# A change to a kernel

A Trainium2 kernel in raw Bass. Each change is traced through the code before it is run; then its result is given, and at the end why.

## The inputs

From the reference program:

~~~python
kernel_name = 'mk_conv_attn_hybrid_d2_conv_nchw512_r4_58bc52'
~~~

The reference program's inputs, by name, type and shape:

~~~text
x: float32 [16, 128, 32, 32]
L0_conv_W1: float32 [8, 8, 16]
L0_conv_W2: float32 [8, 16, 8]
L0_conv_M1: float32 [8, 8]
L0_conv_M2: float32 [8, 8]
L1_attn_W_qkv: float32 [128, 512]
L1_attn_W_out: float32 [256, 128]
L1_attn_b_out: float32 [128]
L1_ffn_w1: float32 [8, 128, 256]
L1_ffn_b1: float32 [8, 256]
L1_ffn_w2: float32 [8, 256, 128]
L1_ffn_b2: float32 [8, 128]
L1_ffn_wg: float32 [128, 8]
L1_ffn_bg: float32 [8]
~~~

## The kernel

This version passes the check below. Parts that the changes do not touch are left out, as marked.

~~~python
from contextlib import ExitStack
import numpy as np
import concourse.bass as bass
from concourse import mybir
F32 = mybir.dt.float32
BF16 = mybir.dt.bfloat16
F32R = mybir.dt.float32r
ALU = mybir.AluOpType
ACT = mybir.ActivationFunctionType
AX = mybir.AxisListType
P = 128
IMAGES = 16
SIDE = 32
TOK = SIDE * SIDE
TILES = TOK // P
BANK = 512
HALVES = TOK // BANK
HEADS, DH = 8, 16
GROUP = 4
# ... lines 20 to 24 left out
EXPERTS, FF = 8, 256
FT = FF // P
SLICES = EXPERTS * FT
# ... lines 28 to 31 left out
PAIRS = len(Q_PARTS)
SHIFT_ROW = PAIRS * DH
STACK = SHIFT_ROW + 3
STEPS = HEADS * TILES
QUADS = GROUPS * TILES
GROUP_ROWS = GROUP * TILES
FFN_STEPS = HALVES * SLICES
WIDES = HALVES * EXPERTS
AHEAD = 3
HID_BUFS, PART_BUFS, WIDE_BUFS = 5, 3, 3
ROWS_INC = PAIRS * 16
STACK_INC = 2 * 16
# ... lines 44 to 68 stand in the diff
    def basis(freq):
        r = np.cos(np.pi * freq * (np.arange(SIDE) + 0.5) / SIDE) / np.sqrt(SIDE)
# ... lines 71 to 73 left out
    for i, (u, v) in enumerate(zip(DCT_X, DCT_Y)):
# ... lines 75 to 94 left out
def build(nc, a, out):
    nc.disable_value_cache = True
    with ExitStack() as ctx:
        def sb(name, shape, dt=F32):
            return ctx.enter_context(nc.sbuf_tensor(name, shape, dt))
        def sem(name):
            return ctx.enter_context(nc.semaphore(name))
# ... lines 102 to 125 left out
        minus_half = sb("minus_half", [P, IMAGES])
        zero = sb("zero", [P, 1])
# ... lines 128 to 131 left out
        slope = sb("slope", [P, IMAGES])
        offset = sb("offset", [P, IMAGES])
# ... lines 134 to 140 stand in the diff
        q_parts = sb("q_parts", [P, 3, TOK], BF16)
        k_parts = sb("k_parts", [P, 3, TOK], BF16)
        rest = sb("rest", [P, TOK])
        on_ch = rest
        q_stack = sb("q_stack", [STACK, HEADS, TOK], BF16)
        k_stack = sb("k_stack", [STACK, HEADS, TOK], BF16)
        v_aug = sb("v_aug", [P, TILES, HEADS, 32])
        z = sb("z", [P, TILES, P])
        half_max = sb("half_max", [P, HALVES, STEPS])
        row_max = sb("row_max", [P, STEPS])
        max_parts = sb("max_parts", [GROUP_ROWS, 3, P], BF16)
        max_rest = sb("max_rest", [GROUP_ROWS, P])
        o_sb = (rest[:, :], k_parts[:, 0:2, :].rearrange("p a b -> p (a b)").bitcast(F32))
# ... lines 154 to 180 left out
        ps = ctx.enter_context(nc.psum_tensor("ps", [P, 8, BANK], F32))
        SIDE_A, SIDE_B, O_BANKS = 4, 6, 6
# ... lines 183 to 191 left out
        setup_pool = sem("setup_pool")
        setup_chain = sem("setup_chain")
        setup_done = sem("setup_done")
# ... lines 195 to 197 left out
        x_next_in = sem("x_next_in")
        x_now_in = sem("x_now_in")
        x1_done = sem("x1_done")
        res_done = sem("res_done")
# ... lines 202 to 207 stand in the diff
        norm_done = sem("norm_done")
        n2_high = sem("n2_high")
# ... lines 210 to 212 left out
        q_high = sem("q_high")
        k_high = sem("k_high")
        qk_split = sem("qk_split")
        dve_split = sem("dve_split")
        rows_out = sem("rows_out")
# ... lines 218 to 220 left out
        full_ready = sem("full_ready")
        max_done = sem("max_done")
# ... lines 223 to 228 left out
        exp_done = sem("exp_done")
        value_done = sem("value_done")
        half_done = sem("half_done")
        o_copied = sem("o_copied")
# ... lines 233 to 265 left out
        def flat(lo):
            return ps[:, lo:lo + 2, :].rearrange("p a b -> p (a b)")
        def tiles(lo):
            return ps[:, lo:lo + 2, :].rearrange("p a (b c) -> p (a b) c", c=P)
        block = ctx.enter_context(nc.Block())
        @block.sync
        def _(sp):
# ... lines 273 to 291 left out
            def load_stacks(g):
                for p in range(2):
                    heads = slice(g * GROUP + 2 * p, g * GROUP + 2 * p + 2)
                    for stack, rows in ((q_stack, q_rows), (k_stack, k_rows)):
                        by_row = rows.rearrange("s (d h) t -> (s d) h t", h=HEADS)
                        sp.dma_start(stack[0:SHIFT_ROW, heads, :], by_row[:, heads, :]).then_inc(stack_in[2 * g + p], 16)
# ... lines 298 to 303 left out
            sp.wait_ge(rows_out, ROWS_INC)
# ... lines 305 to 309 left out
            def image(i, nxt, prep):
# ... lines 311 to 318 left out
                if nxt:
                    sp.wait_ge(rows_out, written)
# ... lines 321 to 333 left out
            sp.wait_ge(rows_out, IMAGES * ROWS_INC)
        @block.gpsimd
        def _(pool):
            pool.memset(minus_half[:, :], -0.5).then_inc(setup_pool, 1)
# ... lines 338 to 351 stand in the diff
                                   hid_high[m % PART_BUFS].bitcast(F32), ALU.subtract).then_inc(low_done, 1)
            def experts(i, j, ffn, nxt, prep):
# ... lines 354 to 356 left out
                for m in range(FFN_STEPS):
                    if i is not None and m == AT_ROOT2:
# ... lines 359 to 364 stand in the diff
                    if ffn:
# ... lines 366 to 373 stand in the diff
            experts(IMAGES - 2, IMAGES - 3, True, True, False)
            experts(IMAGES - 1, IMAGES - 2, True, False, False)
            experts(None, IMAGES - 1, True, False, False)
        @block.tensor
        def _(pe):
            def small(bank, rows, cols, lhs_t, rhs):
                return pe.matmul(ps[0:rows, bank, 0:cols], lhs_t, rhs, start=True, stop=True)
# ... lines 381 to 405 left out
            def turn_x(k):
                pe.wait_ge(x1_done, k + 1)
                for t in range(TILES):
                    mm = pe.transpose(tiles(SIDE_A)[:, t, :], x_in[:, 0, t * P:(t + 1) * P], ident[:, :])
                mm.then_inc(turned[0], 1)
            def turn_back_n1(k):
                pe.wait_ge(tok_done[0], k + 1)
# ... lines 413 to 415 left out
            def project(k, w, lo, ready):
                pe.wait_ge(norm_done, k + 1)
                for c in range(HALVES):
                    mm = pe.matmul(ps[:, lo + c, :], w[:, :], norm_ch[:, c * BANK:(c + 1) * BANK], start=True, stop=True)
                mm.then_inc(ready, 1)
            def values_and_z(k, r):
                if r:
                    pe.wait_ge(vz_done, k * 4 + 2)
                for t in range(4 * r, 4 * r + 4):
                    mm = pe.matmul(ps[:, SIDE_A + t // 2 % 2, (t % 2) * 2 * P:(t % 2 + 1) * 2 * P],
# ... lines 426 to 441 stand in the diff
                          start=True, stop=True).then_inc(max_turned, 1)
            def turn_back_n2(j):
                pe.wait_ge(tok_done[1], j + 1)
                for t in range(TILES):
                    mm = pe.transpose(tiles(SIDE_A)[:, t, :], norm_tok[:, 1, t, :], ident[:, :])
# ... lines 447 to 472 left out
            def values(i, u, c):
                g, t = divmod(u, TILES)
                if u == TILES:
                    pe.wait_ge(o_copied, i * 4 + c + 1)
# ... lines 477 to 479 left out
                if t == TILES - 1:
                    mm.then_inc(half_done, 1)
                elif c == HALVES - 1:
                    mm.then_inc(value_done, 1)
            def values_at(i, s):
                u, r = divmod(s - GROUP + 1, GROUP)
                if u >= 0 and r in VALUES_AT:
                    values(i, u, VALUES_AT.index(r))
            def attention(i, j, ffn, nxt):
                pe.wait_ge(vz_done, i * 4 + 4)
                scores(i, 0)
                scores(i, 1)
                for s in range(STEPS):
# ... lines 493 to 500 stand in the diff
                        pe.wait_ge(max_split, i * 2 + 2)
                        turn_back_n2(j)
                    if ffn and s == AT_LOGITS:
                        gate_logits(j)
                    if ffn and s == AT_GATES:
                        turn_gates(j)
                    if nxt and s == AT_FIRST:
# ... lines 508 to 518 stand in the diff
                if g == 0:
                    pe.wait_ge(o_copied, i * 4 + 4)
                else:
                    pe.wait_ge(o_scaled, i * 2 + 1)
                for t in range(TILES):
                    mm = pe.transpose(tiles(SIDE_B)[:, t, :], o_sb[g][:, t * P:(t + 1) * P], ident[:, :])
# ... lines 525 to 543 left out
            def turn_t2(i):
# ... lines 545 to 547 left out
                mm.then_inc(turned[1], 1)
# ... lines 549 to 552 left out
            def first(j, m):
                c, n = divmod(m, SLICES)
                if m >= 2:
                    pe.wait_ge(hidden_done, j * FFN_STEPS + m - 1)
                at = slice(c * BANK, (c + 1) * BANK)
                three_passes(m % 2, w_in, n, n2[:, 0, at], n2[:, 1, at], True, True).then_inc(hidden_ready, 1)
            def second(j, m):
                c, n = divmod(m, SLICES)
                pe.wait_ge(low_done, j * FFN_STEPS + m + 1)
# ... lines 562 to 569 left out
            def biases(j, c):
                if c:
                    pe.wait_ge(result_done, j * HALVES + 1)
                pe.matmul(ps[:, YB, :], bias_rows[:, :], gate_t[:, c * BANK:(c + 1) * BANK], start=True, stop=False)
            def experts(i, j, ffn, nxt, prep):
                if ffn:
# ... lines 576 to 578 left out
                    first(j, 1)
                    wide(j, 1)
# ... lines 581 to 600 stand in the diff
                        if m == AT_BACK_O:
                            turn_back_o(i)
# ... lines 603 to 605 left out
                        if m == AT_OUT:
# ... lines 607 to 609 left out
                    if nxt and m == AT_VZ[0]:
                        pe.wait_ge(max_done, i * 2 * STEPS + 2 * STEPS + 2 * (MAX_AFTER_PREP - 1) + 2)
# ... lines 612 to 614 left out
                    if prep:
# ... lines 616 to 622 left out
                        if m == AT_K:
                            pe.wait_ge(tok_done[1], i + 1)
                            project(i + 2, wk, SIDE_B, k_ready)
                    if ffn:
                        if m % 2 == 0 and m // 2 + 2 < WIDES:
                            wide(j, m // 2 + 2)
                        if m + AHEAD < FFN_STEPS:
                            first(j, m + AHEAD)
                        if m == SLICES:
                            biases(j, 1)
                        second(j, m)
                if ffn and i is not None:
                    pe.wait_ge(result_done, i * HALVES)
                if prep:
                    pe.wait_ge(qk_split, i * 2 + 6)
                if nxt and not prep:
                    pe.wait_ge(tok_done[1], i + 1)
            pe.wait_ge(setup_done, 1)
            pe.wait_ge(setup_pool, 3)
            turn_x(0)
            turn_back_n1(0)
            project(0, wq, SIDE_A, q_ready)
            project(0, wk, SIDE_B, k_ready)
            pe.wait_ge(qk_split, 1)
# ... lines 647 to 651 left out
            project(1, wq, SIDE_A, q_ready)
            pe.wait_ge(qk_split, 2)
            project(1, wk, SIDE_B, k_ready)
# ... lines 655 to 665 stand in the diff
                attention(i, i - 1, True, True)
                experts(i, i - 1, True, True, True)
# ... lines 668 to 676 left out
        def _(act):
            with act.Fori(0, IMAGES // 2) as i:
                for j in range(2):
                    act.wait_ge(stats_done, i * 2 + j)
                    act.dma_start(x_in[:, j, :], a["x"][i * 2 + j]).then_inc(x_setup_in, 16)
            act.wait_ge(stats_done, IMAGES)
            act.dma_start(x_in[:, 0, :], a["x"][0]).then_inc(x_next_in, 16)
            act.wait_ge(setup_pe, 6)
            act.activation(se[0:SPLITS, 10, :], ps[0:SPLITS, 5, 0:IMAGES], ACT.Exp, scale=-1.0).then_inc(setup_act, 1)
# ... lines 686 to 691 stand in the diff
            def high_part(k, lo, ready, parts, done):
                act.wait_ge(ready, k + 1)
                act.activation(parts[:, 0, :], flat(lo), ACT.Copy).then_inc(done, 1)
            def vz_out(k, r):
                for b in range(2 * r, 2 * r + 2):
# ... lines 697 to 700 left out
                    for t in range(2):
                        last = act.activation(z[:, 2 * b + t, :], pair[:, t, P:2 * P], ACT.Copy,
                                              scale=decay_norm[:, 2 * b + t:2 * b + t + 1])
                    last.then_inc(vz_done, 1)
            def n2_high_out(j):
                act.wait_ge(back[1], j + 1)
                act.activation(n2[:, 0, :], flat(SIDE_A), ACT.Copy).then_inc(n2_high, 1)
# ... lines 708 to 710 left out
            def gates_out(j):
                act.wait_ge(gates_turned, j + 1)
                both = ps[0:3 * EXPERTS, SIDE_A:SIDE_A + 2, :].rearrange("p a b -> p (a b)")
                act.activation(gate_t[:, :], both, ACT.Copy).then_inc(gates_copied, 1)
                act.activation(gate_t_bf[:, :], both, ACT.Copy).then_inc(gates_copied, 1)
            def attention(i, j, ffn, prep):
                if prep:
                    act.wait_ge(turned[0], i + 2)
                    act.dma_start(x_in[:, 0, :], a["x"][i + 2]).then_inc(x_next_in, 16)
                for s in range(STEPS):
                    u, r = divmod(s, GROUP)
                    if s == AT_LOAD:
                        if ffn:
                            act.wait_ge(t2_copied, i)
                        act.dma_start(x_in[:, 1, :], a["x"][i]).then_inc(x_now_in, 16)
                    if ffn and s == AT_BACK2 + 2:
# ... lines 727 to 731 left out
                    act.wait_ge(score_ready, i * STEPS + s + 1)
                    if u >= 2 and r == 0:
                        if u - 2 < TILES - 1:
                            act.wait_ge(value_done, i * VALUES_INC + u - 1)
                        elif u - 2 == TILES - 1:
                            act.wait_ge(half_done, i * 4 + 2)
                        else:
# ... lines 739 to 744 stand in the diff
                    act.wait_ge(hidden_used, j * FFN_STEPS + m - PART_BUFS + 1)
                act.activation(hid_high[m % PART_BUFS], hidden[m % HID_BUFS], ACT.Copy).then_inc(high_done, 1)
            def wide_out(j, w):
                act.wait_ge(wide_ready, j * WIDES + w + 1)
                if w >= WIDE_BUFS:
                    act.wait_ge(hidden_done, j * FFN_STEPS + FT * (w - WIDE_BUFS + 1))
                act.activation(gate_wide[w % WIDE_BUFS], ps[:, CB, :], ACT.Copy).then_inc(wide_done, 1)
            def store(j, c):
# ... lines 753 to 769 stand in the diff
                        if m == AT_Q:
                            act.wait_ge(rows_out, i * ROWS_INC + 2 * ROWS_INC)
                            high_part(i + 2, SIDE_A, q_ready, q_parts, q_high)
                        if m == AT_K:
                            high_part(i + 2, SIDE_B, k_ready, k_parts, k_high)
                    if ffn:
                        if m % 2 == 0 and m // 2 + 2 < WIDES:
                            wide_out(j, m // 2 + 2)
                        if m + AHEAD < FFN_STEPS:
                            high_hidden(j, m + AHEAD)
                        if m == SLICES + 1:
# ... lines 781 to 787 stand in the diff
                high_part(k, SIDE_A, q_ready, q_parts, q_high)
                high_part(k, SIDE_B, k_ready, k_parts, k_high)
                if k == 0:
                    act.wait_ge(turned[0], 1)
                    act.dma_start(x_in[:, 0, :], a["x"][1]).then_inc(x_next_in, 16)
                    vz_out(0, 0)
                    vz_out(0, 1)
            attention(0, None, False, True)
            experts(0, None, False, True, True)
# ... lines 797 to 809 left out
        def _(dve):
            dve.wait_ge(const_in, CONST_INC)
            dve.tensor_copy(pick_bf[:, :], picks).then_inc(dot_done, 1)
            with dve.Fori(0, IMAGES // 2) as i:
                for j in range(2):
                    dve.wait_ge(x_setup_in, (i * 2 + j + 1) * 16)
                    dve.wait_ge(stats_done, i * 2 + j)
                    for c in range(HALVES):
                        last = dve.bn_stats(stat13[:, j, 6 * c:6 * c + 6], x_in[:, j, c * BANK:(c + 1) * BANK])
                    last.then_inc(bn_done, 1)
# ... lines 820 to 826 left out
            for n in range(IMAGES):
                last = dve.bn_aggr(moments[:, n, :], stats[:, n, 0:12])
            last.then_inc(aggr_done, 1)
# ... lines 830 to 838 left out
            link(dve.tensor_copy(offset[:, :], ps[:, 0, 0:IMAGES]))
            link(dve.tensor_tensor(se[:, 1, :], se[:, 0, :], offset[:, :], ALU.subtract))
            link(dve.tensor_tensor(se[:, 1, :], se[:, 1, :], se[:, 1, :], ALU.mult))
            dve.tensor_tensor(se[:, 2, :], se[:, 1, :], moments[:, :, 1], ALU.add).then_inc(setup_dve, 1)
            dve.wait_ge(setup_pe, 2)
            dve.tensor_scalar(se[:, 3, :], ps[:, 1, 0:IMAGES], 1e-5, None, ALU.add).then_inc(setup_dve, 1)
# ... lines 845 to 851 stand in the diff
            dve.wait_ge(setup_pe, 5)
            dve.tensor_scalar(se[0:SPLITS, 7, :], ps[0:SPLITS, 3, 0:IMAGES], 0.0, None, ALU.max).then_inc(setup_dve, 1)
            dve.tensor_scalar(se[0:SPLITS * HID, 8, :], ps[0:SPLITS * HID, 4, 0:IMAGES], 0.0, None,
                              ALU.max).then_inc(setup_dve, 1)
            dve.wait_ge(setup_act, 1)
            link(dve.tensor_scalar(se[0:SPLITS, 10, :], se[0:SPLITS, 10, :], 1.0, None, ALU.add))
# ... lines 858 to 867 left out
            dve.tensor_copy(wvz[:, P:2 * P], ps[:, 0, 0:P]).then_inc(setup_dve, 1)
            dve.wait_ge(setup_pe, 10)
            for r in range(3):
                last = dve.tensor_tensor(bias3[:, r, :], b2_t[:, :], ps[:, 1, 0:EXPERTS], ALU.add)
            last.then_inc(setup_dve, 1)
            link(dve.tensor_scalar(neg_b1[:, :], b1[:, :], -1.0, None, ALU.mult))
# ... lines 874 to 887 stand in the diff
                dve.wait_ge(turned[j], k + 1)
                for t in range(TILES):
                    last = dve.bn_stats(norm6[:, j, t, :], tiles(lo)[:, t, :])
                last.then_inc(bn_taken[j], 1)
# ... lines 892 to 895 left out
                dve.tensor_tensor(v[:, 2, :], s_even, s_odd, ALU.add).then_inc(norm_step[j], 1)
                dve.wait_ge(norm_step[j], base + 1)
                dve.tensor_scalar(v[:, 3, :], v[:, 0, :], 0.5, None, ALU.mult)
                dve.tensor_tensor(v[:, 4, :], v[:, 1, :], v[:, 1, :], ALU.mult).then_inc(norm_step[j], 1)
                dve.wait_ge(norm_step[j], base + 2)
                dve.scalar_tensor_tensor(v[:, 5, :], v[:, 4, :], P / 4.0, v[:, 2, :], ALU.mult,
# ... lines 902 to 913 stand in the diff
                if not (n == 0 and isinstance(k, int) and k == 0):
                    dve.wait_ge(qk_split, k * 2 + n)
# ... lines 916 to 923 stand in the diff
                    dve.tensor_reduce(half_max[:, c, n:n + 1], ps[:, SIDE_A + c, :], AX.X, ALU.max).then_inc(max_done, 1)
            def shift(k, g):
                at = slice(g * GROUP_ROWS, (g + 1) * GROUP_ROWS)
                turn = k * 2 + g
                dve.wait_ge(max_done, k * 2 * STEPS + (g + 1) * STEPS)
# ... lines 929 to 933 left out
                dve.tensor_scalar(max_parts[:, 0, :], turned_max, -1.0, None, ALU.mult).then_inc(max_step, 1)
                dve.wait_ge(max_step, turn * MAX_CHAIN + 1)
                dve.scalar_tensor_tensor(max_rest[:, :], turned_max, -1.0, max_parts[:, 0, :], ALU.mult,
                                         ALU.subtract).then_inc(max_step, 1)
                dve.wait_ge(max_step, turn * MAX_CHAIN + 2)
                dve.tensor_copy(max_parts[:, 1, :], max_rest[:, :]).then_inc(max_step, 1)
                dve.wait_ge(max_step, turn * MAX_CHAIN + 3)
                dve.tensor_tensor(max_parts[:, 2, :], max_rest[:, :], max_parts[:, 1, :],
                                  ALU.subtract).then_inc(max_split, 1)
            def n2_low_out(j):
                dve.wait_ge(n2_high, j + 1)
                dve.tensor_tensor(n2[:, 1, :], flat(SIDE_A), n2[:, 0, :].bitcast(F32), ALU.subtract).then_inc(n2_done, 1)
            def choose(j):
                dve.wait_ge(logits_ready, j + 1)
                steps = [0]
                def then(ins, go=True):
                    steps[0] += 1
                    ins.then_inc(gate_step, 1)
                    if go:
                        dve.wait_ge(gate_step, j * GATE_CHAIN + steps[0])
# ... lines 954 to 972 left out
                dve.tensor_tensor(gate_v[:, 2, :], gap, best, ALU.subtract).then_inc(gap_done, 1)
# ... lines 974 to 979 left out
                then(dve.tensor_tensor(by_expert(gate[:, 7, :]), by_expert(gate[:, 5, :]), wide(gate_v[:, 6, :]), ALU.mult))
                then(dve.tensor_tensor(gate[:, 0, :], gate[:, 6, :], gate[:, 7, :], ALU.add))
                for r in range(2):
                    then(dve.tensor_copy(gate_bf[:, :], gate[:, r, :]))
                    then(dve.tensor_copy(gate3[:, :, r, :], by_expert(gate_bf[:, :])), go=False)
# ... lines 985 to 1012 stand in the diff
                dve.reciprocal(o_recip[:, g, :, :], by_head[:, :, :, DH]).then_inc(recip_done, 1)
                dve.wait_ge(recip_done, i * 2 + g + 1)
                dve.tensor_tensor(on_tok.rearrange("p t (h d) -> p t h d", d=DH)[:, :, g * GROUP:(g + 1) * GROUP, :],
                                  by_head[:, :, :, 0:DH],
                                  o_recip[:, g, :, :].unsqueeze(3).broadcast_to([P, TILES, GROUP, DH]),
                                  ALU.mult).then_inc(o_scaled, 1)
            def add_attention(i):
                dve.wait_ge(attn_ready, i + 1)
                dve.wait_ge(res_done, i + 1)
                dve.scalar_tensor_tensor(t2_next, flat(SIDE_B), b_out[:, 0:1], x_in[:, 1, :], ALU.add,
                                         ALU.add).then_inc(t2_done, 1)
            def activate(j, m):
                n, w = m % SLICES, m // FT
                dve.wait_ge(hidden_ready, j * FFN_STEPS + m + 1)
                dve.wait_ge(wide_done, j * WIDES + w + 1)
                if m >= HID_BUFS:
                    dve.wait_ge(low_done, j * FFN_STEPS + m - HID_BUFS + 1)
                dve.scalar_tensor_tensor(hidden[m % HID_BUFS], ps[:, m % 2, :], neg_b1[:, n:n + 1],
                                         gate_wide[w % WIDE_BUFS], ALU.max, ALU.mult).then_inc(hidden_done, 1)
            def result(j, c):
                at = slice(c * BANK, (c + 1) * BANK)
                dve.wait_ge(hidden_used, j * FFN_STEPS + (c + 1) * SLICES)
                dve.wait_ge(t2_copied, j + 1)
                dve.tensor_tensor(t2[:, at], t2[:, at], ps[:, YB, :], ALU.add).then_inc(result_done, 1)
            def experts(i, j, ffn, nxt, prep):
                if ffn:
                    for m in range(AHEAD):
                        activate(j, m)
# ... lines 1041 to 1071 stand in the diff
                            split(i + 2, 1, SIDE_B, k_high, k_parts)
                    if ffn and m + AHEAD < FFN_STEPS:
                        activate(j, m + AHEAD)
# ... lines 1075 to 1083 stand in the diff
                view = raw.rearrange("p (n c) -> p n c", c=P)
                link(dve.tensor_copy(w[:, 0, :, :], view))
                link(dve.tensor_tensor(w[:, 1, :, :], view, w[:, 0, :, :].bitcast(F32), ALU.subtract))
            dve.sem_inc(setup_done, 1)
# ... lines 1088 to 1094 stand in the diff
            with dve.Fori(1, IMAGES - 2) as i:
                attention(i, i - 1, True, True)
# ... lines 1097 to 1140 left out
~~~

## The check

Each version is built for the chip and then run in the instruction-level simulator with its race detector on. The run must end, and the outputs must be finite and agree with the reference within bounds. A version can fail by a data race, a semaphore race, a deadlock, NaN or inf, wrong values, a read of memory that it has not written, or a refusal by the build. The simulator fills memory that was never written with NaN and refuses most reads of bytes that still belong to an earlier tile.

## Change 1, to the kernel above

~~~diff
--- before.py
+++ after.py
@@ -44,25 +44,28 @@
 SHIFT_INC = 3 * 16
 STORE_INC = HALVES * 16
 VALUES_INC = QUADS - GROUPS
-NORM_CHAIN, SPLIT_CHAIN, MAX_CHAIN, GATE_CHAIN = 4, 2, 3, 24
-MAX_SECOND = tuple(range(44, 64))
-AT_SHIFT2 = 20
-AT_BACK2, AT_LOGITS, AT_GATES = 22, 24, 32
+NORM_CHAIN, ROOT_CHAIN, SPLIT_CHAIN, MAX_CHAIN, GATE_CHAIN = 4, 2, 2, 3, 24
+MAX_EARLY = 44
+MAX_SECOND = dict(zip([s for s in range(25) if s % 5 != 4], range(MAX_EARLY, STEPS)))
+MAX_FIRST = dict(zip([s for s in range(37, STEPS) if s % 5 != 4], range(GROUP_ROWS)))
+MAX_TAIL = len(MAX_FIRST)
+AT_SHIFT1 = GROUP_ROWS - MAX_TAIL
+MAX_AFTER_PREP = 33
+MAX_BESIDE = {m: MAX_TAIL + m for m in range(AT_SHIFT1)}
+MAX_BESIDE.update(zip([AT_SHIFT1 + 1] + list(range(FFN_STEPS - MAX_EARLY + MAX_AFTER_PREP, FFN_STEPS)),
+                      range(GROUP_ROWS, MAX_EARLY)))
+AT_FIRST = min(MAX_FIRST)
+AT_SHIFT2 = 25
+AT_BACK2, AT_LOGITS, AT_GATES = 27, 29, 36
 GAP_LAG = 4
 AT_COPY_O = (33, 35)
 VALUES_AT = (0, 2)
 AT_LOAD = 12
-AT_FIRST, IN_SCORES = 38, 25
-MAX_TAIL = {m: IN_SCORES + m for m in range(GROUP_ROWS - IN_SCORES)}
-AT_SHIFT1 = 7
-MAX_AFTER_PREP = 34
-MAX_EARLY = {8: (32,), 9: (33,)}
-MAX_EARLY.update({22 + k: (MAX_AFTER_PREP + k,) for k in range(10)})
 AT_TURN_O, AT_BACK_O = (1, 3), 5
 DECAY_TILES = {6: (0, 1), 7: (2, 3), 8: (4, 5), 9: (6, 7)}
-AT_OUT, AT_RESIDUAL, AT_TURN_T2, AT_ROOT2, AT_NORM2 = 10, 4, 12, 13, 16
-AT_VZ = (10, 12)
-AT_AFFINE, AT_TURN_X, AT_ROOT1, AT_NORM1, AT_BACK1, AT_Q, AT_K = 6, 14, 15, 18, 19, 20, 21
+AT_OUT, AT_RESIDUAL, AT_TURN_T2, AT_ROOT2, AT_NORM2 = 10, 4, 12, 13, 15
+AT_VZ = (14, 15)
+AT_AFFINE, AT_TURN_X, AT_ROOT1, AT_NORM1, AT_BACK1, AT_Q, AT_K = 6, 16, 17, 19, 20, 21, 22
 DCT_X = (0, 0, 1, -1, 0, 3, 0, 2)
 DCT_Y = (0, 1, 0, -1, 3, 0, 2, 0)
 def shape_constants():
@@ -134,7 +137,7 @@
         x_in = sb("x_in", [P, 2, TOK])
         norm6 = sb("norm6", [P, 2, TILES, 6])
         norm_v = sb("norm_v", [P, 2, 7, TILES])
-        norm_rs = sb("norm_rs", [P, 2, TILES])
+        norm_rs = sb("norm_rs", [P, 2, 3, TILES])
         norm_tok = sb("norm_tok", [P, 2, TILES, P])
         on_tok = norm_tok[:, 0, :, :]
         norm_ch = sb("norm_ch", [P, TOK])
@@ -202,6 +205,7 @@
         turned = [sem(f"turned{k}") for k in (1, 2)]
         bn_taken = [sem(f"bn_taken{k}") for k in (1, 2)]
         norm_step = [sem(f"norm_step{k}") for k in (1, 2)]
+        root_step = [sem(f"root_step{k}") for k in (1, 2)]
         rs_done = [sem(f"rs_done{k}") for k in (1, 2)]
         tok_done = [sem(f"tok_done{k}") for k in (1, 2)]
         back = [sem(f"back{k}") for k in (1, 2)]
@@ -338,14 +342,23 @@
             pool.memset(v_aug[:, :, :, :], 0.0).then_inc(setup_pool, 1)
             pool.wait_ge(setup_pool, 2)
             pool.memset(v_aug[:, :, :, DH:DH + 1], 1.0).then_inc(setup_pool, 1)
-            pool.memset(zero[:, :], 0.0)
-            pool.wait_ge(setup_pool, 3)
+            pool.memset(zero[:, :], 0.0).then_inc(setup_pool, 1)
+            pool.wait_ge(setup_pool, 4)
             pool.wait_ge(setup_dve, 3)
             pool.tensor_tensor(se[:, 4, :], se[:, 3, :], minus_half[:, :], ALU.pow).then_inc(setup_pool, 1)
             def reciprocal_root(k, j):
                 pool.wait_ge(norm_step[j], (k + 1) * NORM_CHAIN)
-                pool.tensor_tensor(norm_rs[:, j, :], norm_v[:, j, 6, :], minus_half[:, 0:TILES],
-                                   ALU.pow).then_inc(rs_done[j], 1)
+                pool.tensor_tensor(norm_rs[:, j, 0, :], norm_v[:, j, 6, :], minus_half[:, 0:TILES],
+                                   ALU.pow).then_inc(root_step[j], 1)
+                pool.wait_ge(root_step[j], k * ROOT_CHAIN + 1)
+                pool.tensor_tensor(norm_rs[:, j, 1, :], norm_v[:, j, 3, :], norm_rs[:, j, 0, :],
+                                   ALU.mult).then_inc(root_step[j], 1)
+                pool.wait_ge(root_step[j], k * ROOT_CHAIN + 2)
+                pool.tensor_tensor(norm_rs[:, j, 2, :], zero[:, :].broadcast_to([P, TILES]), norm_rs[:, j, 1, :],
+                                   ALU.subtract).then_inc(rs_done[j], 1)
+            def split(k, n, parts):
+                pool.wait_ge(dve_split, (k * 2 + n + 1) * SPLIT_CHAIN)
+                pool.tensor_tensor(parts[:, 2, :], rest[:, :], parts[:, 1, :], ALU.subtract).then_inc(qk_split, 1)
             def low_part(j, m):
                 pool.wait_ge(high_done, j * FFN_STEPS + m + 1)
                 pool.tensor_tensor(hid_low[m % PART_BUFS], hidden[m % HID_BUFS],
@@ -359,6 +372,10 @@
                         reciprocal_root(i, 1)
                     if prep and m == AT_ROOT1:
                         reciprocal_root(i + 2, 0)
+                    if prep and m == AT_Q:
+                        split(i + 2, 0, q_parts)
+                    if prep and m == AT_K:
+                        split(i + 2, 1, k_parts)
                     if ffn and m + AHEAD < FFN_STEPS:
                         low_part(j, m + AHEAD)
                 if i is not None:
@@ -366,8 +383,10 @@
                         pool.wait_ge(stored, i * STORE_INC)
                     pool.wait_ge(t2_done, i + 1)
                     pool.tensor_tensor(t2[:, :], t2_next, zero[:, :].broadcast_to([P, TOK]), ALU.add).then_inc(t2_copied, 1)
-            reciprocal_root(0, 0)
-            reciprocal_root(1, 0)
+            for k in range(2):
+                reciprocal_root(k, 0)
+                split(k, 0, q_parts)
+                split(k, 1, k_parts)
             experts(0, None, False, True, True)
             with pool.Fori(1, IMAGES - 2) as i:
                 experts(i, i - 1, True, True, True)
@@ -426,16 +445,15 @@
                                    norm_ch[:, t * P:(t + 1) * P], wvz[:, :], start=True, stop=True)
                     if t % 2:
                         mm.then_inc(vz_ready, 1)
-            def full_scores(k, n):
+            def full_scores(k, n, c):
                 h, t = divmod(n, TILES)
-                if n % (2 * TILES) == 0:
+                if n % (2 * TILES) == 0 and c == 0:
                     pe.wait_ge(stack_in[h // 2], k * STACK_INC + STACK_INC)
-                for c in range(HALVES):
-                    if n > 0:
-                        pe.wait_ge(max_done, k * 2 * STEPS + 2 * n - 1 + c)
-                    pe.matmul(ps[:, SIDE_A + c, :], q_stack[0:SHIFT_ROW, h, t * P:(t + 1) * P],
-                              k_stack[0:SHIFT_ROW, h, c * BANK:(c + 1) * BANK], start=True,
-                              stop=True).then_inc(full_ready, 1)
+                if n > 0:
+                    pe.wait_ge(max_done, k * 2 * STEPS + 2 * n - 1 + c)
+                pe.matmul(ps[:, SIDE_A + c, :], q_stack[0:SHIFT_ROW, h, t * P:(t + 1) * P],
+                          k_stack[0:SHIFT_ROW, h, c * BANK:(c + 1) * BANK], start=True,
+                          stop=True).then_inc(full_ready, 1)
             def turn_maxima(k, g):
                 pe.wait_ge(max_joined, k * 2 + g + 1)
                 pe.matmul(ps[0:GROUP_ROWS, SIDE_A, 0:P], row_max[:, g * GROUP_ROWS:(g + 1) * GROUP_ROWS], ident[:, :],
@@ -493,8 +511,6 @@
                     if s + 2 < STEPS:
                         pe.wait_ge(exp_done, i * STEPS + s + 1)
                         scores(i, s + 2)
-                    if s < len(MAX_SECOND):
-                        full_scores(i, MAX_SECOND[s])
                     if s == AT_SHIFT2:
                         turn_maxima(i, 1)
                     if ffn and s == AT_BACK2:
@@ -508,11 +524,15 @@
                         pe.wait_ge(max_split, i * 2 + 2)
                         if ffn:
                             pe.wait_ge(gates_copied, j * 2 + 2)
-                    if nxt and AT_FIRST <= s < AT_FIRST + IN_SCORES:
-                        full_scores(i + 1, s - AT_FIRST)
-                    if s == STEPS - 1:
-                        pe.wait_ge(exp_done, i * STEPS + STEPS)
-                    values_at(i, s)
+                    for c in range(HALVES):
+                        if s in MAX_SECOND:
+                            full_scores(i, MAX_SECOND[s], c)
+                        if nxt and s in MAX_FIRST:
+                            full_scores(i + 1, MAX_FIRST[s], c)
+                        if c == 0:
+                            if s == STEPS - 1:
+                                pe.wait_ge(exp_done, i * STEPS + STEPS)
+                            values_at(i, s)
                 for s in range(STEPS, STEPS + GROUP - 1):
                     values_at(i, s)
             def turn_o(i, g):
@@ -581,20 +601,19 @@
                     first(j, 2)
                     biases(j, 0)
                 for m in range(FFN_STEPS):
-                    if nxt and m in MAX_TAIL:
-                        full_scores(i + 1, MAX_TAIL[m])
                     if nxt and m == AT_SHIFT1:
                         turn_maxima(i + 1, 0)
-                    if nxt and m in MAX_EARLY:
-                        if MAX_EARLY[m][0] == GROUP_ROWS:
+                    if nxt and m in MAX_BESIDE:
+                        n = MAX_BESIDE[m]
+                        if n == GROUP_ROWS:
                             pe.wait_ge(max_split, i * 2 + 3)
-                        if MAX_EARLY[m][0] == MAX_AFTER_PREP:
+                        if n == MAX_AFTER_PREP:
                             if prep:
                                 pe.wait_ge(qk_split, i * 2 + 5)
                             else:
                                 pe.wait_ge(vz_done, i * 4 + 8)
-                        for n in MAX_EARLY[m]:
-                            full_scores(i + 1, n)
+                        for c in range(HALVES):
+                            full_scores(i + 1, n, c)
                     if i is not None:
                         if m in AT_TURN_O:
                             turn_o(i, AT_TURN_O.index(m))
@@ -655,11 +674,13 @@
             pe.wait_ge(qk_split, 4)
             pe.wait_ge(setup_done, 2)
             for n in range(GROUP_ROWS):
-                full_scores(0, n)
+                for c in range(HALVES):
+                    full_scores(0, n, c)
             turn_maxima(0, 0)
             pe.wait_ge(max_split, 1)
-            for n in range(GROUP_ROWS, MAX_SECOND[0]):
-                full_scores(0, n)
+            for n in range(GROUP_ROWS, MAX_EARLY):
+                for c in range(HALVES):
+                    full_scores(0, n, c)
             attention(0, None, False, True)
             experts(0, None, False, True, True)
             with pe.Fori(1, IMAGES - 2) as i:
@@ -686,6 +707,20 @@
             act.wait_ge(setup_pe, 7)
             act.activation(se[:, 11, :], ps[:, 6, 0:IMAGES], ACT.Exp, scale=-1.0).then_inc(setup_act, 1)
             act.wait_ge(setup_pool, 3)
+            def affine(k):
+                act.wait_ge(x_next_in, (k + 1) * 16)
+                act.activation(x_in[:, 0, :], x_in[:, 0, :], ACT.Identity, scale=slope[:, bass.ds(k, 1)],
+                               bias=offset[:, bass.ds(k, 1)]).then_inc(x1_done, 1)
+            def residual(i):
+                act.wait_ge(x_now_in, (i + 1) * 16)
+                act.activation(x_in[:, 1, :], x_in[:, 1, :], ACT.Identity, scale=slope[:, bass.ds(i, 1)],
+                               bias=offset[:, bass.ds(i, 1)]).then_inc(res_done, 1)
+            def normalise(k, j, lo):
+                act.wait_ge(rs_done[j], k + 1)
+                for t in range(TILES):
+                    last = act.activation(norm_tok[:, j, t, :], tiles(lo)[:, t, :], ACT.Identity,
+                                          scale=norm_rs[:, j, 0, t:t + 1], bias=norm_rs[:, j, 2, t:t + 1])
+                last.then_inc(tok_done[j], 1)
             def norm_out(k):
                 act.wait_ge(back[0], k + 1)
                 act.activation(norm_ch[:, :], flat(SIDE_A), ACT.Copy).then_inc(norm_done, 1)
@@ -739,6 +774,10 @@
                             act.wait_ge(value_done, i * VALUES_INC + u - 2)
                     act.activation(probs[:, u % 2, r, :], flat(2 * (s % 2)), ACT.Exp,
                                    scale=DH ** -0.5).then_inc(exp_done, 1)
+            def copy_o(i, c, nxt):
+                act.wait_ge(half_done, i * 4 + 2 + c + 1)
+                act.wait_ge(rows_out, i * ROWS_INC + (2 if nxt else 1) * ROWS_INC)
+                act.activation(o_sb[1][:, c * BANK:(c + 1) * BANK], ps[:, O_BANKS + c, :], ACT.Copy).then_inc(o_copied, 1)
             def high_hidden(j, m):
                 act.wait_ge(hidden_done, j * FFN_STEPS + m + 1)
                 if m >= PART_BUFS:
@@ -753,17 +792,28 @@
                 act.wait_ge(result_done, j * HALVES + c + 1)
                 act.dma_start(out[j, :, c * BANK:(c + 1) * BANK], t2[:, c * BANK:(c + 1) * BANK]).then_inc(stored, 16)
             def experts(i, j, ffn, nxt, prep):
+                if i is not None:
+                    copy_o(i, 0, nxt)
+                    copy_o(i, 1, nxt)
                 if ffn:
                     wide_out(j, 0)
                     wide_out(j, 1)
                     for m in range(AHEAD):
                         high_hidden(j, m)
                 for m in range(FFN_STEPS):
+                    if i is not None and m == AT_RESIDUAL:
+                        residual(i)
+                    if prep and m == AT_AFFINE:
+                        affine(i + 2)
                     if i is not None and m == AT_BACK_O:
                         act.wait_ge(on_back, i + 1)
                         act.activation(on_ch[:, :], flat(SIDE_B), ACT.Copy).then_inc(on_done, 1)
                     if nxt and m in AT_VZ:
                         vz_out(i + 1, AT_VZ.index(m))
+                    if i is not None and m == AT_NORM2:
+                        normalise(i, 1, SIDE_B)
+                    if prep and m == AT_NORM1:
+                        normalise(i + 2, 0, SIDE_A)
                     if prep:
                         if m == AT_BACK1:
                             norm_out(i + 2)
@@ -781,7 +831,10 @@
                             store(j, 0)
                 if ffn:
                     store(j, 1)
+            act.wait_ge(setup_done, 1)
             for k in range(2):
+                affine(k)
+                normalise(k, 0, SIDE_A)
                 norm_out(k)
                 if k:
                     act.wait_ge(rows_out, ROWS_INC)
@@ -845,7 +898,7 @@
             dve.wait_ge(setup_dve, 3)
             link(dve.tensor_scalar(se[:, 1, :], offset[:, :], dct_sum[:, 0:1], None, ALU.mult))
             link(dve.tensor_tensor(se[:, 1, :], stats[:, :, 12], se[:, 1, :], ALU.subtract))
-            dve.wait_ge(setup_pool, 4)
+            dve.wait_ge(setup_pool, 5)
             dve.tensor_tensor(se[:, 5, :], se[:, 1, :], se[:, 4, :], ALU.mult).then_inc(setup_dve, 1)
             dve.wait_ge(setup_pe, 3)
             dve.tensor_copy(se[0:SPLITS, 6, :], ps[0:SPLITS, 2, 0:IMAGES]).then_inc(setup_dve, 1)
@@ -874,14 +927,6 @@
             dve.wait_ge(setup_pe, 11)
             link(dve.tensor_copy(bias_rows[:, :], ps[0:3 * EXPERTS, 2, 0:P]))
             dve.sem_inc(setup_done, 1)
-            def affine(k):
-                dve.wait_ge(x_next_in, (k + 1) * 16)
-                dve.tensor_scalar(x_in[:, 0, :], x_in[:, 0, :], slope[:, bass.ds(k, 1)], offset[:, bass.ds(k, 1)],
-                                  ALU.mult, ALU.add).then_inc(x1_done, 1)
-            def residual(i):
-                dve.wait_ge(x_now_in, (i + 1) * 16)
-                dve.tensor_scalar(x_in[:, 1, :], x_in[:, 1, :], slope[:, bass.ds(i, 1)], offset[:, bass.ds(i, 1)],
-                                  ALU.mult, ALU.add).then_inc(res_done, 1)
             def moments_of(k, j, lo):
                 v = norm_v[:, j]
                 base = k * NORM_CHAIN
@@ -902,12 +947,6 @@
                                          ALU.add).then_inc(norm_step[j], 1)
                 dve.wait_ge(norm_step[j], base + 3)
                 dve.tensor_scalar(v[:, 6, :], v[:, 5, :], 1.0 / P, 1e-5, ALU.mult, ALU.add).then_inc(norm_step[j], 1)
-            def normalise(k, j, lo):
-                dve.wait_ge(rs_done[j], k + 1)
-                for t in range(TILES):
-                    last = dve.tensor_scalar(norm_tok[:, j, t, :], tiles(lo)[:, t, :], norm_v[:, j, 3, t:t + 1],
-                                             norm_rs[:, j, t:t + 1], ALU.subtract, ALU.mult)
-                last.then_inc(tok_done[j], 1)
             def split(k, n, lo, high, parts):
                 base = (k * 2 + n) * SPLIT_CHAIN
                 dve.wait_ge(high, k + 1)
@@ -916,8 +955,6 @@
                 dve.tensor_tensor(rest[:, :], flat(lo), parts[:, 0, :], ALU.subtract).then_inc(dve_split, 1)
                 dve.wait_ge(dve_split, base + 1)
                 dve.tensor_copy(parts[:, 1, :], rest[:, :]).then_inc(dve_split, 1)
-                dve.wait_ge(dve_split, base + 2)
-                dve.tensor_tensor(parts[:, 2, :], rest[:, :], parts[:, 1, :], ALU.subtract).then_inc(qk_split, 1)
             def maximum(k, n):
                 for c in range(HALVES):
                     dve.wait_ge(full_ready, k * 2 * STEPS + 2 * n + c + 1)
@@ -985,28 +1022,25 @@
                     then(dve.tensor_tensor(gate[:, r + 1, :], gate[:, r, :], gate_bf[:, :], ALU.subtract))
                 dve.tensor_copy(gate3[:, :, 2, :], by_expert(gate[:, 2, :])).then_inc(gates_done, 1)
                 assert steps[0] == GATE_CHAIN, steps[0]
-            def copy_o(i, g, c):
-                dve.wait_ge(half_done, i * 4 + 2 * g + c + 1)
-                dve.tensor_copy(o_sb[g][:, c * BANK:(c + 1) * BANK], ps[:, O_BANKS + c, :]).then_inc(o_copied, 1)
+            def copy_o(i, c):
+                dve.wait_ge(half_done, i * 4 + c + 1)
+                dve.tensor_copy(o_sb[0][:, c * BANK:(c + 1) * BANK], ps[:, O_BANKS + c, :]).then_inc(o_copied, 1)
             def attention(i, j, ffn, nxt):
                 for s in range(STEPS):
                     if s == AT_COPY_O[0]:
-                        copy_o(i, 0, 0)
+                        copy_o(i, 0)
                     if s == AT_COPY_O[1]:
-                        copy_o(i, 0, 1)
-                    if s < len(MAX_SECOND):
-                        maximum(i, MAX_SECOND[s])
+                        copy_o(i, 1)
                     if s == AT_SHIFT2:
                         shift(i, 1)
                     if ffn and s == AT_BACK2:
                         n2_low_out(j)
                     if ffn and s == AT_LOGITS:
                         choose(j)
-                    if nxt and AT_FIRST <= s < AT_FIRST + IN_SCORES:
-                        maximum(i + 1, s - AT_FIRST)
-                dve.wait_ge(rows_out, i * ROWS_INC + 2 * ROWS_INC if nxt else i * ROWS_INC + ROWS_INC)
-                copy_o(i, 1, 0)
-                copy_o(i, 1, 1)
+                    if s in MAX_SECOND:
+                        maximum(i, MAX_SECOND[s])
+                    if nxt and s in MAX_FIRST:
+                        maximum(i + 1, MAX_FIRST[s])
             def scale_o(i, g):
                 by_head = tiles(SIDE_B).rearrange("p t (r w) -> p t r w", w=32)
                 dve.wait_ge(o_turned, i * 2 + g + 1)
@@ -1041,31 +1075,20 @@
                 for m in range(FFN_STEPS):
                     if ffn and m == SLICES:
                         result(j, 0)
-                    if nxt and m in MAX_TAIL:
-                        maximum(i + 1, MAX_TAIL[m])
                     if nxt and m == AT_SHIFT1:
                         shift(i + 1, 0)
-                    if nxt and m in MAX_EARLY:
-                        for n in MAX_EARLY[m]:
-                            maximum(i + 1, n)
+                    if nxt and m in MAX_BESIDE:
+                        maximum(i + 1, MAX_BESIDE[m])
                     if i is not None:
                         if m in AT_TURN_O:
                             scale_o(i, AT_TURN_O.index(m))
-                        if m == AT_RESIDUAL:
-                            residual(i)
                         if m == AT_OUT:
                             add_attention(i)
                         if m == AT_TURN_T2 + 1:
                             moments_of(i, 1, SIDE_B)
-                        if m == AT_NORM2:
-                            normalise(i, 1, SIDE_B)
                     if prep:
-                        if m == AT_AFFINE:
-                            affine(i + 2)
                         if m == AT_TURN_X + 1:
                             moments_of(i + 2, 0, SIDE_A)
-                        if m == AT_NORM1:
-                            normalise(i + 2, 0, SIDE_A)
                         if m == AT_Q:
                             split(i + 2, 0, SIDE_A, q_high, q_parts)
                         if m == AT_K:
@@ -1075,9 +1098,7 @@
                 if ffn:
                     result(j, 1)
             for k in range(2):
-                affine(k)
                 moments_of(k, 0, SIDE_A)
-                normalise(k, 0, SIDE_A)
                 split(k, 0, SIDE_A, q_high, q_parts)
                 split(k, 1, SIDE_B, k_high, k_parts)
             for w, raw in ((w_in, w_in_raw), (w_out, w_out_raw)):
@@ -1088,7 +1109,7 @@
             for n in range(GROUP_ROWS):
                 maximum(0, n)
             shift(0, 0)
-            for n in range(GROUP_ROWS, MAX_SECOND[0]):
+            for n in range(GROUP_ROWS, MAX_EARLY):
                 maximum(0, n)
             attention(0, None, False, True)
             experts(0, None, False, True, True)
~~~

### Trace

**1. Hunks in order.**
- Constants: new `MAX_SECOND`, `MAX_FIRST`, `MAX_BESIDE`, `AT_*`, `ROOT_CHAIN`.
- `norm_rs` grows to `[P, 2, 3, TILES]`; semaphore pair `root_step` is added.
- Pool: the `zero` memset increments `setup_pool`; `reciprocal_root` gets three steps; a new `split` writes `parts[:, 2, :]`; setup loop rewritten.
- PE: `full_scores` takes one half `c`; attention and experts use the new dicts, the setup loops `MAX_EARLY` (banks 4, 5).
- ACT: gains `affine`, `residual`, `normalise` and `copy_o` for group 1.
- DVE: loses those, loses the third step of `split`, waits `setup_pool` 5, and its loops follow the new dicts.

**2. `setup_pool`.** Increments are now `minus_half` 1, `v_aug` 2, ones 3, `zero` 4, the pow 5. Pool waits 4 before the pow and DVE waits 5 after it. The waits for 3 on PE and ACT still follow the ones memset: a Pool instruction completes only when all eight cores have signalled, and each core takes them in order. `zero` is complete before `reciprocal_root` reads it.

**3. Root chain.** Row 0 is the pow, row 1 is mean × row 0, and row 2 is 0 − row 1. The waits `k * ROOT_CHAIN + 1` and `+ 2` are 1, 2 for k=0 and 3, 4 for k=1; two increments per k agree. The mean `v[:, 3, :]` precedes the fourth `norm_step` increment in the DVE FIFO, and Pool waits for that increment. ACT computes x·rs − mean·rs, the same normalisation. Could `norm_rs` be overwritten while ACT reads it? The next moments wait on `turned[0]`, thus on `x1_done` from an ACT `affine` that stands after `normalise` on the in-order ACT queue. Row 1 (j=1) is held likewise through `residual`, `res_done` and `t2_done`.

**4. `affine` on ACT.** It reads `slope` and `offset` after `act.wait_ge(setup_done, 1)`, which DVE raises after its setup block. The writer of `slope` is among lines left out. Identity with per-partition scale and bias is the affine form the Trainium skill's ScalarE page gives for ACTIVATE, and cheap functions such as identity are in every table set.

**5. Pool `split`.** It waits `dve_split >= (k*2+n+1)*2`, the second DVE increment for that split. Is `rest` overwritten early? The next DVE split waits `qk_split, k * 2 + n`, which Pool now raises. `copy_o(i, 0)` on DVE follows `half_done`, behind PE's `qk_split, i * 2 + 6` at the end of the preceding experts. The buffers are ordered.

**6. `copy_o`.** DVE gives `o_copied` counts 1, 2 of an image and ACT counts 3, 4. ACT first waits `half_done` i*4+3, which PE can raise only after waiting for both DVE counts at `u == TILES`. The increments are therefore ordered. The group 1 target is `k_parts`, and the `rows_out` wait moved with it.

**7. Dicts.** `SLICES` = 8·2 = 16, `FFN_STEPS` = 32, `GROUP_ROWS` = 32.
- `MAX_SECOND`: 20 steps (0–3, 5–8, … 20–23) carry scores 44..63.
- `MAX_FIRST`: 37..63 without 39, 44, 49, 54, 59 gives 22 steps, scores 0..21. `MAX_TAIL` = 22, `AT_SHIFT1` = 10.
- `MAX_BESIDE`: m 0..9 carry 22..31. Then `[11] + range(32 - 44 + 33, 32)` = 11, 21, 22, … 31, twelve steps for 32..43.

Every score appears once. Score 33, equal to `MAX_AFTER_PREP`, falls at m = 21.

**8. Attention order.** The last second-group maximum is at s=23, the shift at 25, and the first new score at 37 after waits on `max_split` and `gates_copied`. The ACT position of `gates_out` is left out, so its distance is not judged. DVE's two `copy_o` calls stand at 33 and 35, and PE needs them at 35 and 37. DVE has them ahead of its maximum at 37, so no cycle arises on those lines.

**9. Experts, m = 21.** Does score 33 still come after the preparation it waits for? The constants say `AT_BACK1, AT_Q, AT_K` = 20, 21, 22. Previously they were 19, 20, 21, with score 33 at m = 22, after both projections. Now score 33 sits on the same trip as `AT_Q`.

Take the first call, `experts(0, None, False, True, True)`: i = 0, prep true. On PE at m = 21, `n == MAX_AFTER_PREP` executes `pe.wait_ge(qk_split, i * 2 + 5)`, a wait for 5. Setup made four splits, (0,0), (0,1), (1,0), (1,1), so `qk_split` is 4. The fifth is Pool's `split(i + 2, 0, q_parts)`, which waits `dve_split >= (2*2+0+1)*2 = 10`.

Setup left `dve_split` at 8. Counts 9 and 10 come only from DVE's `split(i + 2, 0, SIDE_A, q_high, q_parts)` under `if m == AT_Q`, at m = 21.

**10. DVE at m = 21.** The printed order in the trip is `if nxt and m in MAX_BESIDE: maximum(i + 1, MAX_BESIDE[m])`, and only afterwards the `if prep:` part with `split`. So DVE meets `maximum(1, 33)` first. It waits `full_ready >= 128 + 66 + 1 = 195`. PE has issued scores 0..32 of image 1, so `full_ready` is 128 + 66 = 194. The 195th increment is the matmul behind PE's wait for `qk_split` 5.

The circle is: PE waits for Pool's split, Pool for DVE's split, DVE's queue stands at the maximum, and the maximum waits for PE. All links are on printed lines. Could anything else raise `qk_split`? The diff removes the DVE increment, leaving Pool's `split` as its visible source, and the old DVE split would stand behind the same maximum anyway. PE's q projection is on a left-out line; if it stands at `AT_Q` in the prep part it is behind the same wait as well, a second closure, but the circle does not need it.

**11. Remaining places.** `AT_VZ` 14 waits for `max_done` of score 32, done at m = 11. The shift at m = 10 has maximum 31 at m = 9 ahead of it on DVE, and score 32 waits `max_split` 2i+3, which that shift raises. SIDE_B use at 12, 13, 15 and 22 is guarded by `t2_done`, `turned[1]`, `rs_done` and `tok_done[1]`.

**12. Weighing.** The buffers and counters moved to ACT and Pool hold on the printed lines. The circle at m = 21 of the first `experts` call arises on every schedule, since it is made of program order and counts alone. No earlier fault was found in the setup or in attention 0. Forecast: the kernel stops in the first expert block, with PE, DVE and Pool waiting on one another.

Verdict before the run: it deadlocks (chance of passing: 3 in 100).

### Result

The version deadlocked.

~~~text
DeadlockException: Deadlock detected!
simulate(): machine quiescent with 12 timeline(s) still parked — deadlock:
  Core 0: PE waits for PL, PL waits for DVE, DVE waits for PE.
  The program has branches, so an instruction said to be still to come may never run.
  Core 0: PE is stuck at I-1765 (EventSemaphore, just before kernel.py:454): qk_split (Sem137) is 4 and must be >= 5. PL I-292 (TensorTensor, kernel.py:361) would add 1, but PL is stuck at it; 3 more instructions would add to it.
  Core 0: PL is stuck at I-292 (TensorTensor, kernel.py:361): dve_split (Sem138) is 8 and must be >= 10. DVE I-9882 (TensorTensor, kernel.py:955) would add 1, but comes 3 instructions after I-9877, where DVE is stuck; 7 more instructions would add to it.
  Core 0: DVE is stuck at I-9877 (TensorReduce, kernel.py:961): full_ready (Sem146) is 194 and must be >= 195. PE I-1766 (Matmult, kern
~~~

## Trying a fix

Steps 9 and 10 found it: PE holds `qk_split` at 4 of 5, PL `dve_split` at 8 of 10, DVE `full_ready` at 194 of 195; the text is cut there. Score 33 must precede the preparation, and score 34 must follow `AT_Q`, as `MAX_AFTER_PREP` 34 gives.

~~~diff
--- before.py
+++ after.py
@@ -51,7 +51,7 @@
 MAX_TAIL = len(MAX_FIRST)
 AT_SHIFT1 = GROUP_ROWS - MAX_TAIL
-MAX_AFTER_PREP = 33
+MAX_AFTER_PREP = 34
 MAX_BESIDE = {m: MAX_TAIL + m for m in range(AT_SHIFT1)}
-MAX_BESIDE.update(zip([AT_SHIFT1 + 1] + list(range(FFN_STEPS - MAX_EARLY + MAX_AFTER_PREP, FFN_STEPS)),
+MAX_BESIDE.update(zip([AT_SHIFT1 + 1, AT_SHIFT1 + 2] + list(range(FFN_STEPS - MAX_EARLY + MAX_AFTER_PREP, FFN_STEPS)),
                       range(GROUP_ROWS, MAX_EARLY)))
 AT_FIRST = min(MAX_FIRST)
~~~

Trips 11, 12 and 22 to 31 carry scores 32 to 43, each once. At m = 21 no maximum precedes the query split, so `qk_split` reaches 5 before PE needs it at m = 22. Score 33 at m = 12 uses banks 4 and 5, and `AT_VZ` waits for its maximum. The risk is a second fault in later, left-out code, such as DMA order or the moved ACT work, that the deadlock hid. Chance of passing: 82 in 100.

The patched version passed the check.

The run confirms that the patched version ends, race-free and within bounds in the simulator; it was not run on a chip. The patch cures the fault and adds no wait. That `qk_split` reaches 5 also needs PE's query projection, which raises `q_ready` on a left-out line; the passing run bears out that it comes before the guarded score. It gives up score 33 at m = 21 beside the preparation, and `AT_VZ` now waits for its maximum too. "Score 33 must precede the preparation" is too strong: with its guard it could also stand after `AT_Q`, for instance sharing m = 22.

## Why change 1 failed

The deciding rule is program order in the code: DVE's queue cannot pass the maximum that is printed before its split, so with this order inside a trip the guarded score has to stand on a later trip than `AT_Q`. On the same trip it could stand only if both PE's score and DVE's maximum came after that trip's preparation. Before the change it did: score 34 at m = 22, two trips after `AT_Q` at 20.

A chip would hang too: the waits are unsatisfiable, which the Trainium skill's page on debugging hangs lists as a cause.

The trace in hindsight. Steps 9 and 10 decided it, and their circle holds.

Step 9 is false in "with score 33 at m = 22": the old `MAX_EARLY` had `9: (33,)`, so score 33 stood at m = 9. The guarded score at m = 22 was 34, after `AT_Q` 20 and `AT_K` 21, and that distance protected the passing kernel.

Step 11's claim about `t2_done` rested partly on left-out lines of `turn_t2`. Its `AT_VZ` wait was for the maximum of score 32; in the patched version it is for that of score 33, which stands at m = 12, still before `AT_VZ[0]` at 14.

The failing run settles that setup and the first attention ran. The position of `gates_out`, which needs `ffn`, was not reached there; the patched version ran through it and passed.

To carry over. When constants that place work on shared loop trips are renumbered, recompute the trip of each guarded item. Then, on each engine, check that the producer of the awaited count does not stand after a consumer of the work that the wait holds back.
